# A change to a kernel

A Trainium2 kernel in raw Bass. Each change is traced through the code before it is run; then its result is given, and at the end why.

## The inputs

From the reference program:

~~~python
kernel_name = 'mk_macaron_d1_jaxref_r8_4761d8'
_drawn_inputs = setup_inputs
def setup_inputs(seed: int=0):
    np.random.seed(seed)
    _w = jnp.asarray
    def _L0_attn_setup():
        import jax, jax.numpy as jnp
        import numpy as np
        B, S, D = (2, 256, 256)
        H = 16
        HD = D // H
        key = jax.random.key(seed)
        ks = jax.random.split(key, 6)
        s = 1.0 / np.sqrt(D)
        return {'inputs': jax.random.normal(ks[0], (B, S, D), dtype=jnp.float32), 'w_q': jax.random.normal(ks[1], (D, D), dtype=jnp.float32) * s, 'w_k': jax.random.normal(ks[2], (D, D), dtype=jnp.float32) * s, 'w_v': jax.random.normal(ks[3], (D, D), dtype=jnp.float32) * s, 'w_o': jax.random.normal(ks[4], (D, D), dtype=jnp.float32) * s, 'b_o': jax.random.normal(ks[5], (D,), dtype=jnp.float32) * 0.02}
    _L0_attn_in = _L0_attn_setup()
    def _L0_ffn_setup():
        import jax, jax.numpy as jnp
        import numpy as np
        NUM_EXPERTS = 8
        TOP_K = 2
        key = jax.random.key(seed)
        ks = jax.random.split(key, 5)
        B, L, D, H = (2, 256, 256, 512)
        return {'layer_input': jax.random.normal(ks[0], (B, L, D), jnp.float32), 'router_weight': jax.random.normal(ks[1], (NUM_EXPERTS, D), jnp.float32) * 0.02, 'w_in': jax.random.normal(ks[2], (NUM_EXPERTS, 2 * H, D), jnp.float32) * 0.02, 'w_out': jax.random.normal(ks[3], (NUM_EXPERTS, D, H), jnp.float32) * 0.02, 'bias': jax.random.normal(ks[4], (D,), jnp.float32) * 0.02}
    _L0_ffn_in = _L0_ffn_setup()
    _d = {'L0_attn_inputs': _L0_attn_in['inputs'], 'L0_attn_w_q': _L0_attn_in['w_q'], 'L0_attn_w_k': _L0_attn_in['w_k'], 'L0_attn_w_v': _L0_attn_in['w_v'], 'L0_attn_w_o': _L0_attn_in['w_o'], 'L0_attn_b_o': _L0_attn_in['b_o'], 'L0_ffn_router_weight': _L0_ffn_in['router_weight'], 'L0_ffn_w_in': _L0_ffn_in['w_in'], 'L0_ffn_w_out': _L0_ffn_in['w_out'], 'L0_ffn_bias': _L0_ffn_in['bias']}
    _x0 = _d['L0_attn_inputs']
    _d['L0_attn_inputs'] = jax.random.normal(jax.random.fold_in(jax.random.key(seed), 1), (4, 256, 256), dtype=_x0.dtype)
    del _x0
    return _d
def setup_inputs(seed=0):
    import zlib
    import numpy as np
    out = dict(_drawn_inputs(seed))
    spreads = {}
    factors = {'L0_attn_b_o': 2.732,
     'L0_ffn_router_weight': 3.912,
     'L0_ffn_w_in': 3.387,
     'L0_ffn_w_out': 3.394}
    for name, (base, spread) in spreads.items():
        noise = np.random.default_rng([zlib.crc32(name.encode()), seed]).standard_normal(out[name].shape)
        drawn = base * np.exp(spread * noise) if base else spread * noise
        out[name] = jnp.asarray(drawn.astype(out[name].dtype))
    for name, factor in factors.items():
        out[name] = (out[name] * factor).astype(out[name].dtype)
    return out
~~~

## The kernel

This version passes the check below. Parts that the changes do not touch are left out, as marked.

~~~python
from contextlib import ExitStack
import numpy as np
import concourse.bass as bass
from concourse import mybir
ALU = mybir.AluOpType
ACT = mybir.ActivationFunctionType
F32 = mybir.dt.float32
F16 = mybir.dt.float16
BF16 = mybir.dt.bfloat16
I32 = mybir.dt.int32
F32R = mybir.dt.float32r
AX_X = mybir.AxisListType.X
P = 128
BATCH, SEQ, D = 4, 256, 256
T = BATCH * SEQ
TILES = T // P
DK = D // P
E, TOPK, H = 8, 2, 512
HK = H // P
HEADS, HD = 16, 16
HPC = P // HD
VW = HD + 1
BLOCKS = (TOPK * T + E * (P - 1)) // P
EVEN, ODD = (BLOCKS + 1) // 2, BLOCKS // 2
PAIRS = TOPK * TILES
NEG = -1.0e30
AHEAD = 4
PEELED = 3
LOOPED = (BLOCKS - 2 - PEELED) // 2
AFTER = PEELED + 2 * LOOPED
STAGES = 3
CONSTS = 20
TPAIRS = TILES // 2
EPS = 1e-5
def build(nc, x_in, wq_in, wk_in, wv_in, wo_in, bo_in, wr_in, win_in, wout_in, bias_in, out):
    with ExitStack() as ctx:
        def sb(name, shape, dt=F32):
            return ctx.enter_context(nc.sbuf_tensor(name, shape, dt))
        def sem(name):
            return ctx.enter_context(nc.semaphore(name))
        bank = [ctx.enter_context(nc.psum_tensor(f"bank{i}", [P, 512], F32)) for i in range(8)]
        xn_dram = nc.dram_tensor("xn_scratch", (T, D), F32, kind="Internal").ap()
        y_dram = nc.dram_tensor("y_scratch", (TOPK * T + BLOCKS * P, D), F32, kind="Internal").ap()
        w_hi = sb("w_hi", [P, E, DK, 2 * H], F32R)
        w_lo = sb("w_lo", [P, E, DK, 2 * H], F32R)
        w_out = sb("w_out", [P, E, HK, D])
        xT_hi = [sb(f"xT_hi{u}", [P, DK, P], F32R) for u in range(2)]
        xT_lo = [sb(f"xT_lo{u}", [P, DK, P], F32R) for u in range(2)]
        arena = sb("arena", [P, 2560 + TOPK * TILES * D])
        def view(base, at, shape, dt=F32, names="abc"):
            words = int(np.prod(shape)) * (1 if dt in (F32, I32) else 2) // (1 if dt in (F32, I32) else 4)
            v = base[:, at:at + words]
            if dt != F32:
                v = v.bitcast(dt)
            if len(shape) > 1:
                dims = names[:len(shape)]
                v = v.rearrange(f"p ({' '.join(dims)}) -> p {' '.join(dims)}", **dict(zip(dims[1:], shape[1:])))
            return v, at + words
        w_out_words = w_out[:, :, :, :].rearrange("p e c d -> p (e c d)")
        free_experts = E - 2 * STAGES
        stage = [view(w_out_words, (free_experts + 2 * i) * HK * D, [DK, 2 * H])[0] for i in range(STAGES)]
        xn, at = view(arena, 0, [TILES, D])
        xnT, at = view(arena, at, [DK, T])
# ... lines 64 to 66 left out
        qT, at = view(arena, at, [DK, SEQ])
        kT, at = view(arena, at, [DK, SEQ])
        k_head = [None] * 4
        for i in range(4):
            k_head[i], at = view(arena, at, [SEQ])
        attn_w = [None] * 4
        at = 0
        for i in range(4):
            attn_w[i], at = view(w_out_words, at, [DK, D])
        wq, wk, wv, wo = attn_w
        v, at = view(w_out_words, at, [TILES, HEADS, VW])
        probs, probsT = [None] * 3, [None] * 2
        for i in range(3):
            probs[i], at = view(w_out_words, at, [3, P])
        for i in range(2):
            probsT[i], at = view(w_out_words, at, [3, P])
        ctxv, at = view(w_out_words, at, [2, HEADS, HD])
        ctxT, at = view(w_out_words, at, [DK, SEQ])
        xb, y = [None] * 2, [None] * 2
        at = 0
# ... lines 87 to 89 left out
        sa, at = view(arena, at, [H])
        g, at = view(arena, at, [H])
        gT, at = view(arena, at, [HK, P])
        y_in, at = view(arena, at, [TOPK, TILES, D])
# ... lines 94 to 96 left out
        ident = sb("ident", [P, P])
        ident_b = sb("ident_b", [P, P], BF16)
        neg_mask = sb("neg_mask", [P, P], BF16)
        before = sb("before", [P, P], F16)
# ... lines 101 to 108 left out
        head_mask = sb("head_mask", [P, HPC])
# ... lines 110 to 131 left out
        placed = sb("placed", [P, TOPK, TILES, E])
# ... lines 133 to 144 left out
        neg_max = [sb(f"neg_max{u}", [P, 2]) for u in range(4)]
        inv_sum = sb("inv_sum", [P, 2, HEADS])
        x_loaded = [sem(f"x_loaded{i}") for i in range(TPAIRS)]
        small_loaded = sem("small_loaded")
        attn_w_loaded = sem("attn_w_loaded")
# ... lines 150 to 187 left out
        ones_ready = sem("ones_ready")
        v_done = sem("v_done")
        v_ready = sem("v_ready")
        q_done = sem("q_done")
        k_done = sem("k_done")
        q_ready = sem("q_ready")
        k_ready = sem("k_ready")
        k_head_ready = sem("k_head_ready")
        scores_done = sem("scores_done")
        max_done = sem("max_done")
        probs_ready = sem("probs_ready")
        probsT_done = sem("probsT_done")
        probsT_even = sem("probsT_even")
        probsT_odd = sem("probsT_odd")
        pv_done = sem("pv_done")
        inv_ready = sem("inv_ready")
        ctx_ready = sem("ctx_ready")
        ctxT_done = sem("ctxT_done")
        ctxT_ready = sem("ctxT_ready")
        o_done = sem("o_done")
        attn_added = sem("attn_added")
        block = ctx.enter_context(nc.Block())
        def after_first(f, j, n):
            return f or not isinstance(j, int) or j >= n
        def bc(ap, axis, shape):
            return ap.unsqueeze(axis).to_broadcast(shape)
# ... lines 214 to 218 left out
        def _(sp):
            for i in range(TPAIRS):
                rows = slice(2 * i, 2 * i + 2)
                sp.dma_start(x[:, rows, :], x_rows[:, rows, :]).then_inc(x_loaded[i], 16)
            sp.dma_start(wr[:, :, :], wr_in.rearrange("(k p) e -> p k e", p=P)).then_inc(small_loaded, 16)
            sp.dma_start(bias_half[:, :], bias_in.partition_broadcast(P)).then_inc(small_loaded, 16)
            sp.dma_start(bo[:, :], bo_in.partition_broadcast(P)).then_inc(small_loaded, 16)
            def load_w_out(first, last):
                sp.dma_start(w_out[:, first:last, :, :],
                             wout_in[first:last].rearrange("e (k p) n -> p (e k) n", p=P)).then_inc(wout_loaded, 16)
            def split(e):
                sp.wait_ge(w_hi_ready, e + 1)
# ... lines 231 to 262 left out
        def _(pool):
# ... lines 264 to 296 left out
            def inverse_root(phase):
                for i in range(TPAIRS):
                    pool.wait_ge(var_ready, TPAIRS * phase + i + 1)
                    two = slice(2 * i, 2 * i + 2)
                    pool.tensor_tensor(rstd[:, two], var_eps[:, two], minus_half[:, two], ALU.pow).then_inc(rstd_ready, 1)
# ... lines 302 to 305 left out
            def add_bias(phase, b):
                pool.wait_ge(xn_ready, TILES * (phase + 1))
                pool.tensor_tensor(x[:, :, :], x[:, :, :], bc(b[:, :], 1, [P, TILES, D]), ALU.add)\
                    .then_inc(bias_added, 1)
# ... lines 310 to 320 left out
            def ffn(f):
                inverse_root(2 * f)
                if f == 0:
                    for e in range(E):
                        split_back(e)
                pool.wait_ge(plan_ready, f + 1)
                pool.wait_ge(xn_stored, 16 * (f + 1))
                if f:
                    for i in range(TPAIRS):
                        pool.wait_ge(y_loaded[i], 16 * TOPK)
                for j in range(AHEAD):
                    gather(f, j)
                for j in range(BLOCKS):
                    if j + AHEAD < BLOCKS:
                        gather(f, j + AHEAD)
                    scatter(f, j)
                    if j == 2:
                        add_bias(2 * f, bias_half)
# ... lines 339 to 341 left out
            pool.wait_ge(attn_w_loaded, 64)
            pool.memset(v[:, :, :, HD:VW], 1.0).then_inc(ones_ready, 1)
            with pool.Fori(0, BATCH) as b:
                pool.wait_ge(k_ready, b + 1)
                for h in range(HEADS):
                    if h >= 4:
                        pool.wait_ge(scores_done, b * HEADS + (h - 3))
                    pool.tensor_tensor(k_head[h % 4][:, :], kT[:, h // HPC, :],
                                       head_mask[:, h % HPC:h % HPC + 1].to_broadcast([P, SEQ]), ALU.mult).then_inc(k_head_ready, 1)
            ffn(1)
        @block.scalar
        def _(act):
# ... lines 354 to 359 left out
            def split_front(e):
                act.wait_ge(stage_loaded[e % STAGES], 16 * (e // STAGES + 1))
                act.activation(w_hi[:, e, :, :], stage[e % STAGES][:, :, :], ACT.Copy).then_inc(w_hi_ready, 1)
            def copy_xT(f, j, u):
                act.wait_ge(xT_in_psum, f * BLOCKS + j + 1)
# ... lines 365 to 384 left out
            def ffn(f):
# ... lines 386 to 401 left out
                copy_xT(f, 1, 1)
                def body(j, u, of_parity, silu_next=True, copy_next=True):
                    if silu_next:
                        silu(f, j + 1, 1 - u)
                    copy_gT(f, j)
                    if copy_next:
                        copy_xT(f, j + 2, u)
                    copy_y(f, j, u, of_parity + base[u])
# ... lines 410 to 418 left out
            for t in range(TILES):
                act.wait_ge(v_done, t + 1)
                act.activation(v[:, t, :, 0:HD], bank[t % 3][:, 0:D].rearrange("p (h d) -> p h d", h=HEADS), ACT.Copy)\
                    .then_inc(v_ready, 1)
            with act.Fori(0, BATCH) as b:
                act.wait_ge(q_done, b + 1)
                act.activation(qT[:, :, :], bank[7][:, :].rearrange("p (k t) -> p k t", k=DK), ACT.Copy,
                               scale=1.0 / SEQ ** 0.5).then_inc(q_ready, 1)
                for t in range(HEADS + 2):
                    if t < HEADS:
                        act.wait_ge(max_done, b * HEADS + (t + 1))
                        if t >= 3:
                            act.wait_ge(probsT_done, b * HEADS + (t - 2))
                        act.activation(probs[t % 3][:, 0, :], bank[t % 3][:, 0:P], ACT.Exp,
                                       bias=neg_max[t % 4][:, 0:1])
                        act.activation(probs[t % 3][:, 1:3, :], bank[t % 3][:, P:3 * P].rearrange("p (k t) -> p k t", k=2),
                                       ACT.Exp, bias=neg_max[t % 4][:, 1:2]).then_inc(probs_ready, 1)
                    if t >= 2 and t % 2:
                        h = t - 2
                        act.wait_ge(probsT_done, b * HEADS + (h + 1))
                        if h >= 2:
                            act.wait_ge(pv_done, b * HEADS + (h - 1))
                        act.activation(probsT[1][:, :, :], bank[4][:, 0:3 * P].rearrange("p (k t) -> p k t", k=3),
                                       ACT.Copy).then_inc(probsT_odd, 1)
                act.wait_ge(ctxT_done, b + 1)
                act.activation(ctxT[:, :, :], bank[7][:, :].rearrange("p (k t) -> p k t", k=DK), ACT.Copy)\
                    .then_inc(ctxT_ready, 1)
            ffn(1)
        @block.vector
        def _(dve):
            steps = [0]
            def then(ins):
                steps[0] += 1
                ins.then_inc(route_step, 1)
                dve.wait_ge(route_step, steps[0])
            def measure(phase, i):
# ... lines 455 to 460 left out
                then(dve.bn_aggr(mv[:, 2 * i + 1, :], stats[:, 2 * i + 1, :]))
                dve.tensor_scalar(var_eps[:, two], mv[:, two, 1], EPS, None, ALU.add).then_inc(var_ready, 1)
            def scale(phase, i):
                dve.wait_ge(rstd_ready, TPAIRS * phase + i + 1)
                for t in (2 * i, 2 * i + 1):
                    dve.tensor_scalar(xn[:, t, :], x[:, t, :], mv[:, t, 0:1], rstd[:, t:t + 1], ALU.subtract, ALU.mult)\
                        .then_inc(xn_ready, 1)
            def normalise(phase, before=None):
                for i in range(TPAIRS + 1):
                    if i < TPAIRS:
                        if before:
                            before(i)
                        measure(phase, i)
                    if i >= 1 and phase != 1:
                        scale(phase, i - 1)
                if phase == 1:
                    for i in range(TPAIRS):
                        scale(phase, i)
# ... lines 479 to 569 left out
            def ffn(f):
                route(f)
                copy_xT_low(f, 0, 0)
                copy_xT_low(f, 1, 1)
                gated(f, 0, 0)
                def body(j, u, gate_next=True, copy_next=True):
                    if copy_next:
                        copy_xT_low(f, j + 2, u)
                    if gate_next:
                        gated(f, j + 1, 1 - u)
                for j in range(PEELED):
                    body(j, j % 2)
                with dve.Fori(0, LOOPED) as i:
                    for u in range(2):
                        body(i * 2 + (PEELED + u), (PEELED + u) % 2)
                for j in range(AFTER, BLOCKS):
                    body(j, j % 2, j + 1 < BLOCKS, j + 2 < BLOCKS)
                dve.wait_ge(bias_added, 2 * f + 1)
# ... lines 588 to 591 left out
            with dve.Fori(0, BATCH) as b:
                dve.wait_ge(k_done, b + 1)
                dve.tensor_copy(kT[:, :, :], bank[3][:, :].rearrange("p (k t) -> p k t", k=DK)).then_inc(k_ready, 1)
                for t in range(HEADS + 2):
                    if t < HEADS:
                        dve.wait_ge(scores_done, b * HEADS + (t + 1))
                        if t >= 4:
                            dve.wait_ge(probs_ready, b * HEADS + (t - 3))
                        dve.tensor_reduce(neg_max[t % 4][:, 0:1], bank[t % 3][:, 0:P], AX_X, ALU.max, negate=True)
                        dve.tensor_reduce(neg_max[t % 4][:, 1:2], bank[t % 3][:, P:3 * P], AX_X, ALU.max, negate=True)\
                            .then_inc(max_done, 1)
                    if t >= 2 and t % 2 == 0:
                        h = t - 2
                        dve.wait_ge(probsT_done, b * HEADS + (h + 1))
                        if h >= 2:
                            dve.wait_ge(pv_done, b * HEADS + (h - 1))
                        dve.tensor_copy(probsT[0][:, :, :], bank[3][:, 0:3 * P].rearrange("p (k t) -> p k t", k=3))\
                            .then_inc(probsT_even, 1)
                dve.wait_ge(pv_done, b * HEADS + HEADS)
                for qt in range(2):
                    cv = bank[5 + qt][:, 0:HEADS * VW].rearrange("p (h w) -> p h w", w=VW)
                    ins = dve.reciprocal(inv_sum[:, qt, :], cv[:, :, HD])
                ins.then_inc(inv_ready, 1)
                dve.wait_ge(inv_ready, b + 1)
                for qt in range(2):
                    cv = bank[5 + qt][:, 0:HEADS * VW].rearrange("p (h w) -> p h w", w=VW)
                    ins = dve.tensor_tensor(ctxv[:, qt, :, :], cv[:, :, 0:HD], bc(inv_sum[:, qt, :], 2, [P, HEADS, HD]),
                                            ALU.mult)
                ins.then_inc(ctx_ready, 1)
                dve.wait_ge(o_done, b + 1)
                rows = x[:, bass.ds(b * 2, 2), :]
                dve.tensor_tensor(rows, rows, bank[5][:, :].rearrange("p (q d) -> p q d", q=2), ALU.add)\
                    .then_inc(attn_added, 1)
            dve.wait_ge(attn_added, BATCH)
            normalise(2)
# ... lines 627 to 630 left out
        def _(pe):
            def turn(phase):
                for pair in range(TILES // 2):
# ... lines 634 to 636 left out
                    for k in range(DK):
                        for i in range(2):
                            at = k * 256 + i * P
                            last = pe.transpose(bank[pair % 2][:, at:at + P], xn[:, 2 * pair + i, k * P:(k + 1) * P],
                                                ident[:, :])
                    last.then_inc(xnT_in_psum, 1)
            def route(f):
                for i in range(TILES):
# ... lines 645 to 707 left out
            def ffn(f):
# ... lines 709 to 718 left out
                pe.wait_ge(wout_loaded, 16 * (1 + STAGES) + 16 * f * E // 2)
                def body(j, u, of_parity, project_next=True, turn_next=True):
                    if project_next:
                        project(f, j + 1, 1 - u, 0)
# ... lines 723 to 737 left out
            turn(1)
            pe.wait_ge(attn_w_loaded, 64)
            pe.wait_ge(xnT_ready, 8)
            for t in range(TILES):
                if t >= 3:
                    pe.wait_ge(v_ready, t - 2)
                for k in range(DK):
                    last = pe.matmul(bank[t % 3][:, 0:D], xnT[:, k, t * P:(t + 1) * P], wv[:, k, :], start=(k == 0),
                                     stop=(k == DK - 1))
                last.then_inc(v_done, 1)
            pe.wait_ge(v_ready, TILES)
            pe.wait_ge(ones_ready, 1)
            with pe.Fori(0, BATCH) as b:
                for w, to, signal in ((wq, bank[7], q_done), (wk, bank[3], k_done)):
                    for c in range(DK):
                        for k in range(DK):
                            last = pe.matmul(to[:, c * SEQ:(c + 1) * SEQ], w[:, k, c * P:(c + 1) * P],
                                             xnT[:, k, bass.ds(b * SEQ, SEQ)], start=(k == 0), stop=(k == DK - 1))
                    last.then_inc(signal, 1)
                pe.wait_ge(q_ready, b + 1)
                for t in range(HEADS + 3):
                    if t < HEADS:
                        c = t // HPC
                        s = bank[t % 3]
                        pe.wait_ge(k_head_ready, b * HEADS + (t + 1))
                        if t >= 3:
                            pe.wait_ge(probs_ready, b * HEADS + (t - 2))
                        pe.matmul(s[:, 0:P], qT[:, c, 0:P], k_head[t % 4][:, 0:P], start=True, stop=False)
                        pe.matmul(s[:, 0:P], ident_b[:, :], neg_mask[:, :], start=False, stop=True)
                        pe.matmul(s[:, P:3 * P], qT[:, c, P:SEQ], k_head[t % 4][:, :], start=True, stop=False)
                        pe.matmul(s[:, 2 * P:3 * P], ident_b[:, :], neg_mask[:, :], start=False, stop=True)\
                            .then_inc(scores_done, 1)
                    if 2 <= t < HEADS + 2:
                        h = t - 2
                        pe.wait_ge(probs_ready, b * HEADS + (h + 1))
                        if h < 2:
                            pe.wait_ge(k_ready, b + 1)
                        if h >= 2:
                            pe.wait_ge(probsT_odd if h % 2 else probsT_even, b * (HEADS // 2) + h // 2)
                        for i in range(3):
                            last = pe.transpose(bank[3 + h % 2][:, i * P:(i + 1) * P], probs[h % 3][:, i, :], ident[:, :])
                        last.then_inc(probsT_done, 1)
                    if t >= 3:
                        h = t - 3
                        pr = probsT[h % 2]
                        if h % 2:
                            pe.wait_ge(probsT_odd, b * (HEADS // 2) + h // 2 + 1)
                        else:
                            pe.wait_ge(probsT_even, b * (HEADS // 2) + h // 2 + 1)
                        at = slice(h * VW, (h + 1) * VW)
                        v0, v1 = v[:, bass.ds(b * 2, 1), h, :], v[:, bass.ds(b * 2 + 1, 1), h, :]
                        pe.matmul(bank[5][:, at], pr[:, 0, :], v0, start=True, stop=True)
                        pe.matmul(bank[6][:, at], pr[:, 1, :], v0, start=True, stop=False)
                        pe.matmul(bank[6][:, at], pr[:, 2, :], v1, start=False, stop=True).then_inc(pv_done, 1)
                pe.wait_ge(ctx_ready, b + 1)
                for c in range(DK):
                    for qt in range(2):
                        heads = ctxv[:, qt, c * HPC:(c + 1) * HPC, :].rearrange("p h d -> p (h d)")
                        last = pe.transpose(bank[7][:, c * SEQ + qt * P:c * SEQ + (qt + 1) * P], heads, ident[:, :])
                last.then_inc(ctxT_done, 1)
                pe.wait_ge(ctxT_ready, b + 1)
                for qt in range(2):
                    for c in range(DK):
                        last = pe.matmul(bank[5][:, qt * D:(qt + 1) * D], ctxT[:, c, qt * P:(qt + 1) * P], wo[:, c, :],
                                         start=(c == 0), stop=(c == DK - 1))
                last.then_inc(o_done, 1)
            ffn(1)
def kernel(**inputs):
    import concourse.bacc as bacc
    from concourse.bass_utils import run_bass_kernel_spmd
    def lay(name, turned=False):
        a = np.asarray(inputs[name])
        return np.ascontiguousarray(np.swapaxes(a, -1, -2) if turned else a)
# ... lines 811 to 823 left out
    ins = [nc.dram_tensor(f"in_{n}", a.shape, F32, kind="ExternalInput").ap() for n, a in arrays.items()]
    out = nc.dram_tensor("out", (BATCH, SEQ, D), F32, kind="ExternalOutput").ap()
# ... lines 826 to 828 left out
~~~

## The check

Each version is built for the chip and then run in the instruction-level simulator with its race detector on. The run must end, and the outputs must be finite and agree with the reference within bounds. A version can fail by a data race, a semaphore race, a deadlock, NaN or inf, wrong values, a read of memory that it has not written, or a refusal by the build. The simulator fills memory that was never written with NaN and refuses most reads of bytes that still belong to an earlier tile. The race detector takes semaphore waits and drains, with what follows from them, as order. Queue order serves between TensorE's matmuls and transposes, except in the row-tile case below; on another engine it does not order a compute instruction's write after an earlier compute instruction's read, whatever the distance. It also counts as data races, when nothing orders them, two engines on one PSUM bank and 32-partition quadrant, reads included; two matmuls from different row tiles of one tiling mode into one bank and quadrant; and two Pool instructions in which different Q7 cores both read or both write the same 16 partitions, the cores being counted from each operand's start partition. A wait on an engine's compute instruction covers its earlier compute instructions. Most reads of SBUF or PSUM bytes last written under another tensor's name are refused, padding included.

## Change 1, to the kernel above

~~~diff
--- before.py
+++ after.py
@@ -19,7 +19,9 @@
 HK = H // P
 HEADS, HD = 16, 16
 HPC = P // HD
-VW = HD + 1
+HPAIRS = HEADS // 2
+CPAIRS = HPC // 2
+SLAG = 2
 BLOCKS = (TOPK * T + E * (P - 1)) // P
 EVEN, ODD = (BLOCKS + 1) // 2, BLOCKS // 2
 PAIRS = TOPK * TILES
@@ -30,6 +32,10 @@
 AFTER = PEELED + 2 * LOOPED
 STAGES = 3
 CONSTS = 20
+KSLOTS = 2
+VBANK = (0, 1, 3, 4)
+CHUNK_STEP = (0, 3)
+TURN_STEP, OUT_STEP = 5, 6
 TPAIRS = TILES // 2
 EPS = 1e-5
 def build(nc, x_in, wq_in, wk_in, wv_in, wo_in, bo_in, wr_in, win_in, wout_in, bias_in, out):
@@ -43,12 +49,28 @@
         y_dram = nc.dram_tensor("y_scratch", (TOPK * T + BLOCKS * P, D), F32, kind="Internal").ap()
         w_hi = sb("w_hi", [P, E, DK, 2 * H], F32R)
         w_lo = sb("w_lo", [P, E, DK, 2 * H], F32R)
+        with ExitStack() as attn_room:
+            def attn_sb(name, shape, dt=F32):
+                return attn_room.enter_context(nc.sbuf_tensor(name, shape, dt))
+            wq, wk, wv, wo = [attn_sb(name, [P, DK, D]) for name in ("wq", "wk", "wv", "wo")]
+            v = attn_sb("v", [P, TILES, HEADS, 2 * HD], F32R)
+            k_head = [attn_sb(f"k_head{u}", [P, 2, 2, SEQ], F32R) for u in range(KSLOTS)]
         w_out = sb("w_out", [P, E, HK, D])
+        ctxT = wv
         xT_hi = [sb(f"xT_hi{u}", [P, DK, P], F32R) for u in range(2)]
         xT_lo = [sb(f"xT_lo{u}", [P, DK, P], F32R) for u in range(2)]
+        q_hi, q_lo = xT_hi, xT_lo
+        with ExitStack() as attn_room:
+            pT_hi = [attn_sb(f"pT_hi{u}", [P, 3, P], F32R) for u in range(2)]
+            pT_lo = [attn_sb(f"pT_lo{u}", [P, 3, P], F32R) for u in range(2)]
+            ctxv = attn_sb("ctxv", [P, 2, HEADS, HD])
+            attn_sb("xnT_place", [P, DK, T])
+            probs = [attn_sb(f"probs{u}", [P, 2, 3, P]) for u in range(2)]
+            k_hi = attn_sb("k_hi", [P, DK, SEQ], F32R)
+            k_lo = attn_sb("k_lo", [P, DK, SEQ], F32R)
         arena = sb("arena", [P, 2560 + TOPK * TILES * D])
         def view(base, at, shape, dt=F32, names="abc"):
-            words = int(np.prod(shape)) * (1 if dt in (F32, I32) else 2) // (1 if dt in (F32, I32) else 4)
+            words = int(np.prod(shape)) // (1 if dt in (F32, F32R) else 2)
             v = base[:, at:at + words]
             if dt != F32:
                 v = v.bitcast(dt)
@@ -64,24 +86,6 @@
         row_hot, at_hot = view(arena, at, [PAIRS, P], F16)
         blk_hot, at_hot = view(arena, at_hot, [PAIRS, BLOCKS])
         blk_pair, at_hot = view(arena, at_hot, [PAIRS, BLOCKS], F16)
-        qT, at = view(arena, at, [DK, SEQ])
-        kT, at = view(arena, at, [DK, SEQ])
-        k_head = [None] * 4
-        for i in range(4):
-            k_head[i], at = view(arena, at, [SEQ])
-        attn_w = [None] * 4
-        at = 0
-        for i in range(4):
-            attn_w[i], at = view(w_out_words, at, [DK, D])
-        wq, wk, wv, wo = attn_w
-        v, at = view(w_out_words, at, [TILES, HEADS, VW])
-        probs, probsT = [None] * 3, [None] * 2
-        for i in range(3):
-            probs[i], at = view(w_out_words, at, [3, P])
-        for i in range(2):
-            probsT[i], at = view(w_out_words, at, [3, P])
-        ctxv, at = view(w_out_words, at, [2, HEADS, HD])
-        ctxT, at = view(w_out_words, at, [DK, SEQ])
         xb, y = [None] * 2, [None] * 2
         at = 0
         for i in range(2):
@@ -142,7 +146,9 @@
         past = sb("past", [P, BLOCKS, E])
         block_expert_f = sb("block_expert_f", [P, BLOCKS])
         block_expert = sb("block_expert", [P, BLOCKS], I32)
-        neg_max = [sb(f"neg_max{u}", [P, 2]) for u in range(4)]
+        neg_max = [sb(f"neg_max{u}", [P, 2, 2]) for u in range(2)]
+        row_sum = placed[:, :, :, :].rearrange("p k i e -> p (k i e)")\
+            .rearrange("p (b q h) -> p b q h", b=BATCH, q=2)
         inv_sum = sb("inv_sum", [P, 2, HEADS])
         x_loaded = [sem(f"x_loaded{i}") for i in range(TPAIRS)]
         small_loaded = sem("small_loaded")
@@ -185,22 +191,22 @@
         y_done = sem("y_done")
         y_copied = sem("y_copied")
         scattered = [sem(f"scattered{u}") for u in range(2)]
-        ones_ready = sem("ones_ready")
         v_done = sem("v_done")
+        v_hi_ready = sem("v_hi_ready")
         v_ready = sem("v_ready")
-        q_done = sem("q_done")
-        k_done = sem("k_done")
-        q_ready = sem("q_ready")
-        k_ready = sem("k_ready")
+        qk_done = sem("qk_done")
+        qk_hi_ready = sem("qk_hi_ready")
+        qk_ready = sem("qk_ready")
         k_head_ready = sem("k_head_ready")
         scores_done = sem("scores_done")
         max_done = sem("max_done")
         probs_ready = sem("probs_ready")
         probsT_done = sem("probsT_done")
-        probsT_even = sem("probsT_even")
-        probsT_odd = sem("probsT_odd")
+        pT_hi_ready = sem("pT_hi_ready")
+        pT_lo_ready = sem("pT_lo_ready")
         pv_done = sem("pv_done")
         inv_ready = sem("inv_ready")
+        sum_ready = sem("sum_ready")
         ctx_ready = sem("ctx_ready")
         ctxT_done = sem("ctxT_done")
         ctxT_ready = sem("ctxT_ready")
@@ -209,6 +215,14 @@
         block = ctx.enter_context(nc.Block())
         def after_first(f, j, n):
             return f or not isinstance(j, int) or j >= n
+        def reach(eng, signal, count):
+            if not isinstance(count, int) or count > 0:
+                eng.wait_ge(signal, count)
+        def sweep(eng, step):
+            step(0, False, True)
+            with eng.Fori(1, BATCH) as b:
+                step(b, True, True)
+            step(BATCH, True, False)
         def bc(ap, axis, shape):
             return ap.unsqueeze(axis).to_broadcast(shape)
         x_rows = x_in.rearrange("b (j p) d -> p (b j) d", p=P)
@@ -339,15 +353,24 @@
             ffn(0)
             inverse_root(1)
             add_bias(1, bo)
-            pool.wait_ge(attn_w_loaded, 64)
-            pool.memset(v[:, :, :, HD:VW], 1.0).then_inc(ones_ready, 1)
-            with pool.Fori(0, BATCH) as b:
-                pool.wait_ge(k_ready, b + 1)
-                for h in range(HEADS):
-                    if h >= 4:
-                        pool.wait_ge(scores_done, b * HEADS + (h - 3))
-                    pool.tensor_tensor(k_head[h % 4][:, :], kT[:, h // HPC, :],
-                                       head_mask[:, h % HPC:h % HPC + 1].to_broadcast([P, SEQ]), ALU.mult).then_inc(k_head_ready, 1)
+            def mask_keys(b, s):
+                g = b * HPAIRS + (s - SLAG)
+                p = (s - SLAG) % HPAIRS
+                c = p // CPAIRS
+                pool.wait_ge(qk_ready, (b * HPAIRS + (s - SLAG - p)) // HPAIRS * DK + c + 1 if isinstance(b, int)
+                             else b * DK + (c + 1 - (DK if s < SLAG else 0)))
+                reach(pool, scores_done, g + (1 - KSLOTS))
+                for hh in range(2):
+                    h = 2 * p + hh
+                    for part, k in enumerate((k_hi, k_lo)):
+                        ins = pool.tensor_tensor(k_head[s % KSLOTS][:, part, hh, :], k[:, c, :].bitcast(F32),
+                                                 head_mask[:, h % HPC:h % HPC + 1].to_broadcast([P, SEQ]), ALU.mult)
+                ins.then_inc(k_head_ready, 1)
+            def step(b, old, new):
+                for s in range(HPAIRS):
+                    if old if s < SLAG else new:
+                        mask_keys(b, s)
+            sweep(pool, step)
             ffn(1)
         @block.scalar
         def _(act):
@@ -416,33 +439,51 @@
                     body(j, j % 2, j // 2, j + 1 < BLOCKS, j + 2 < BLOCKS)
             ffn(0)
             turn_out(1)
-            for t in range(TILES):
-                act.wait_ge(v_done, t + 1)
-                act.activation(v[:, t, :, 0:HD], bank[t % 3][:, 0:D].rearrange("p (h d) -> p h d", h=HEADS), ACT.Copy)\
-                    .then_inc(v_ready, 1)
-            with act.Fori(0, BATCH) as b:
-                act.wait_ge(q_done, b + 1)
-                act.activation(qT[:, :, :], bank[7][:, :].rearrange("p (k t) -> p k t", k=DK), ACT.Copy,
-                               scale=1.0 / SEQ ** 0.5).then_inc(q_ready, 1)
-                for t in range(HEADS + 2):
-                    if t < HEADS:
-                        act.wait_ge(max_done, b * HEADS + (t + 1))
-                        if t >= 3:
-                            act.wait_ge(probsT_done, b * HEADS + (t - 2))
-                        act.activation(probs[t % 3][:, 0, :], bank[t % 3][:, 0:P], ACT.Exp,
-                                       bias=neg_max[t % 4][:, 0:1])
-                        act.activation(probs[t % 3][:, 1:3, :], bank[t % 3][:, P:3 * P].rearrange("p (k t) -> p k t", k=2),
-                                       ACT.Exp, bias=neg_max[t % 4][:, 1:2]).then_inc(probs_ready, 1)
-                    if t >= 2 and t % 2:
-                        h = t - 2
-                        act.wait_ge(probsT_done, b * HEADS + (h + 1))
-                        if h >= 2:
-                            act.wait_ge(pv_done, b * HEADS + (h - 1))
-                        act.activation(probsT[1][:, :, :], bank[4][:, 0:3 * P].rearrange("p (k t) -> p k t", k=3),
-                                       ACT.Copy).then_inc(probsT_odd, 1)
-                act.wait_ge(ctxT_done, b + 1)
-                act.activation(ctxT[:, :, :], bank[7][:, :].rearrange("p (k t) -> p k t", k=DK), ACT.Copy)\
-                    .then_inc(ctxT_ready, 1)
+            def chunk(b, c):
+                act.wait_ge(qk_done, b * DK + (c + 1))
+                reach(act, scores_done, b * HPAIRS + (CPAIRS * (c + 1) - HPAIRS))
+                act.activation(q_hi[c][:, :, :], bank[7][:, 0:SEQ].rearrange("p (q t) -> p q t", q=2), ACT.Copy, scale=1.0 / SEQ ** 0.5)
+                act.activation(k_hi[:, c, :], bank[7][:, SEQ:2 * SEQ], ACT.Copy).then_inc(qk_hi_ready, 1)
+            def exps(b, s):
+                g = b * HPAIRS + (s - SLAG)
+                p, u = (s - SLAG) % HPAIRS, s % 2
+                batch = b if s >= SLAG else b - 1
+                act.wait_ge(max_done, g + 1)
+                reach(act, probsT_done, g * 2 - 2)
+                for hh in range(2):
+                    h = 2 * p + hh
+                    at = 2 * P * u + P * hh
+                    act.activation(probs[u][:, hh, 0, :], bank[2][:, at:at + P], ACT.Exp, bias=neg_max[u][:, 0, hh:hh + 1],
+                                   accum_out=row_sum[:, bass.ds(batch, 1), 0, h:h + 1])
+                    act.activation(probs[u][:, hh, 1:3, :],
+                                   bank[u][:, hh * SEQ:(hh + 1) * SEQ].rearrange("p (k t) -> p k t", k=2), ACT.Exp,
+                                   bias=neg_max[u][:, 1, hh:hh + 1],
+                                   accum_out=row_sum[:, bass.ds(batch, 1), 1, h:h + 1]).then_inc(probs_ready, 1)
+            def high(b, s):
+                g = b * HPAIRS + (s - SLAG - 1)
+                for hh in range(2):
+                    act.wait_ge(probsT_done, g * 2 + (hh + 1))
+                    reach(act, pv_done, g * 2 + (hh - 1))
+                    act.activation(pT_hi[hh][:, :, :], bank[3 + hh][:, 0:3 * P].rearrange("p (k t) -> p k t", k=3),
+                                   ACT.Copy).then_inc(pT_hi_ready, 1)
+            def step(b, old, new):
+                for s in range(HPAIRS):
+                    if new and s in CHUNK_STEP:
+                        chunk(b, CHUNK_STEP.index(s))
+                    if s == 1 and not old:
+                        for t in range(TILES):
+                            act.wait_ge(v_done, t + 1)
+                            act.activation(v[:, t, :, 0:HD], bank[VBANK[t % 4]][:, 0:D].rearrange("p (h d) -> p h d", h=HEADS),
+                                           ACT.Copy).then_inc(v_hi_ready, 1)
+                    if old and s == TURN_STEP:
+                        act.wait_ge(ctxT_done, b)
+                        act.activation(ctxT[:, :, :], bank[7][:, :].rearrange("p (k t) -> p k t", k=DK), ACT.Copy)\
+                            .then_inc(ctxT_ready, 1)
+                    if old if s < SLAG else new:
+                        exps(b, s)
+                    if old if s < SLAG + 1 else new:
+                        high(b, s)
+            sweep(act, step)
             ffn(1)
         @block.vector
         def _(dve):
@@ -589,39 +630,69 @@
             ffn(0)
             normalise(1, before=lambda i: add_rows(0, i))
             dve.wait_ge(bias_added, 2)
-            with dve.Fori(0, BATCH) as b:
-                dve.wait_ge(k_done, b + 1)
-                dve.tensor_copy(kT[:, :, :], bank[3][:, :].rearrange("p (k t) -> p k t", k=DK)).then_inc(k_ready, 1)
-                for t in range(HEADS + 2):
-                    if t < HEADS:
-                        dve.wait_ge(scores_done, b * HEADS + (t + 1))
-                        if t >= 4:
-                            dve.wait_ge(probs_ready, b * HEADS + (t - 3))
-                        dve.tensor_reduce(neg_max[t % 4][:, 0:1], bank[t % 3][:, 0:P], AX_X, ALU.max, negate=True)
-                        dve.tensor_reduce(neg_max[t % 4][:, 1:2], bank[t % 3][:, P:3 * P], AX_X, ALU.max, negate=True)\
-                            .then_inc(max_done, 1)
-                    if t >= 2 and t % 2 == 0:
-                        h = t - 2
-                        dve.wait_ge(probsT_done, b * HEADS + (h + 1))
-                        if h >= 2:
-                            dve.wait_ge(pv_done, b * HEADS + (h - 1))
-                        dve.tensor_copy(probsT[0][:, :, :], bank[3][:, 0:3 * P].rearrange("p (k t) -> p k t", k=3))\
-                            .then_inc(probsT_even, 1)
-                dve.wait_ge(pv_done, b * HEADS + HEADS)
+            def chunk(b, c):
+                dve.wait_ge(qk_hi_ready, b * DK + (c + 1))
+                dve.scalar_tensor_tensor(q_lo[c][:, :, :], bank[7][:, 0:SEQ].rearrange("p (q t) -> p q t", q=2),
+                                         1.0 / SEQ ** 0.5, q_hi[c][:, :, :].bitcast(F32),
+                                         ALU.mult, ALU.subtract)
+                dve.tensor_tensor(k_lo[:, c, :], bank[7][:, SEQ:2 * SEQ], k_hi[:, c, :].bitcast(F32), ALU.subtract)\
+                    .then_inc(qk_ready, 1)
+            def maxima(b, s):
+                g = b * HPAIRS + (s - SLAG)
+                u = s % 2
+                dve.wait_ge(scores_done, g + 1)
+                reach(dve, probs_ready, g * 2 - 2)
+                dve.tensor_reduce(neg_max[u][:, 0, :], bank[2][:, 2 * P * u:2 * P * (u + 1)].rearrange("p (h k) -> p h k", h=2),
+                                  AX_X, ALU.max, negate=True)
+                dve.tensor_reduce(neg_max[u][:, 1, :], bank[u][:, :].rearrange("p (h k) -> p h k", h=2),
+                                  AX_X, ALU.max, negate=True).then_inc(max_done, 1)
+            def low(b, s):
+                g = b * HPAIRS + (s - SLAG - 1)
+                for hh in range(2):
+                    dve.wait_ge(pT_hi_ready, g * 2 + (hh + 1))
+                    dve.tensor_tensor(pT_lo[hh][:, :, :], bank[3 + hh][:, 0:3 * P].rearrange("p (k t) -> p k t", k=3),
+                                      pT_hi[hh][:, :, :].bitcast(F32), ALU.subtract).then_inc(pT_lo_ready, 1)
+            def divide(b):
+                sums = row_sum[:, bass.ds(b - 1, 1), :, :].rearrange("p o q h -> p (o q) h")
+                dve.wait_ge(pv_done, b * HEADS)
+                dve.reciprocal(inv_sum[:, :, :], sums).then_inc(inv_ready, 1)
                 for qt in range(2):
-                    cv = bank[5 + qt][:, 0:HEADS * VW].rearrange("p (h w) -> p h w", w=VW)
-                    ins = dve.reciprocal(inv_sum[:, qt, :], cv[:, :, HD])
-                ins.then_inc(inv_ready, 1)
-                dve.wait_ge(inv_ready, b + 1)
+                    cv = bank[5 + qt][:, :].rearrange("p (h w) -> p h w", w=2 * HD)
+                    dve.tensor_copy(ctxv[:, qt, :, :], cv[:, :, HD:2 * HD]).then_inc(sum_ready, 1)
+                dve.wait_ge(sum_ready, b * 4 - 2)
                 for qt in range(2):
-                    cv = bank[5 + qt][:, 0:HEADS * VW].rearrange("p (h w) -> p h w", w=VW)
-                    ins = dve.tensor_tensor(ctxv[:, qt, :, :], cv[:, :, 0:HD], bc(inv_sum[:, qt, :], 2, [P, HEADS, HD]),
-                                            ALU.mult)
+                    cv = bank[5 + qt][:, :].rearrange("p (h w) -> p h w", w=2 * HD)
+                    dve.tensor_tensor(ctxv[:, qt, :, :], cv[:, :, 0:HD], ctxv[:, qt, :, :], ALU.add).then_inc(sum_ready, 1)
+                dve.wait_ge(inv_ready, b)
+                dve.wait_ge(sum_ready, b * 4)
+                for qt in range(2):
+                    ins = dve.tensor_tensor(ctxv[:, qt, :, :], ctxv[:, qt, :, :],
+                                            bc(inv_sum[:, qt, :], 2, [P, HEADS, HD]), ALU.mult)
                 ins.then_inc(ctx_ready, 1)
-                dve.wait_ge(o_done, b + 1)
-                rows = x[:, bass.ds(b * 2, 2), :]
-                dve.tensor_tensor(rows, rows, bank[5][:, :].rearrange("p (q d) -> p q d", q=2), ALU.add)\
+            def add_attention(b):
+                dve.wait_ge(o_done, b)
+                rows = x[:, bass.ds(b * 2 - 2, 2), :]
+                dve.tensor_tensor(rows, rows, bank[7][:, :].rearrange("p (q d) -> p q d", q=2), ALU.add)\
                     .then_inc(attn_added, 1)
+            def step(b, old, new):
+                for s in range(HPAIRS):
+                    if new and s in CHUNK_STEP:
+                        chunk(b, CHUNK_STEP.index(s))
+                    if s == 1 and not old:
+                        for t in range(TILES):
+                            dve.wait_ge(v_hi_ready, t + 1)
+                            dve.tensor_tensor(v[:, t, :, HD:2 * HD],
+                                              bank[VBANK[t % 4]][:, 0:D].rearrange("p (h d) -> p h d", h=HEADS),
+                                              v[:, t, :, 0:HD].bitcast(F32), ALU.subtract).then_inc(v_ready, 1)
+                    if old if s < SLAG else new:
+                        maxima(b, s)
+                    if old and s == SLAG + 1:
+                        divide(b)
+                    if old if s < SLAG + 1 else new:
+                        low(b, s)
+                    if old and s == OUT_STEP:
+                        add_attention(b)
+            sweep(dve, step)
             dve.wait_ge(attn_added, BATCH)
             normalise(2)
             ffn(1)
@@ -738,69 +809,91 @@
             turn(1)
             pe.wait_ge(attn_w_loaded, 64)
             pe.wait_ge(xnT_ready, 8)
-            for t in range(TILES):
-                if t >= 3:
-                    pe.wait_ge(v_ready, t - 2)
-                for k in range(DK):
-                    last = pe.matmul(bank[t % 3][:, 0:D], xnT[:, k, t * P:(t + 1) * P], wv[:, k, :], start=(k == 0),
-                                     stop=(k == DK - 1))
-                last.then_inc(v_done, 1)
-            pe.wait_ge(v_ready, TILES)
-            pe.wait_ge(ones_ready, 1)
-            with pe.Fori(0, BATCH) as b:
-                for w, to, signal in ((wq, bank[7], q_done), (wk, bank[3], k_done)):
-                    for c in range(DK):
-                        for k in range(DK):
-                            last = pe.matmul(to[:, c * SEQ:(c + 1) * SEQ], w[:, k, c * P:(c + 1) * P],
-                                             xnT[:, k, bass.ds(b * SEQ, SEQ)], start=(k == 0), stop=(k == DK - 1))
-                    last.then_inc(signal, 1)
-                pe.wait_ge(q_ready, b + 1)
-                for t in range(HEADS + 3):
-                    if t < HEADS:
-                        c = t // HPC
-                        s = bank[t % 3]
-                        pe.wait_ge(k_head_ready, b * HEADS + (t + 1))
-                        if t >= 3:
-                            pe.wait_ge(probs_ready, b * HEADS + (t - 2))
-                        pe.matmul(s[:, 0:P], qT[:, c, 0:P], k_head[t % 4][:, 0:P], start=True, stop=False)
-                        pe.matmul(s[:, 0:P], ident_b[:, :], neg_mask[:, :], start=False, stop=True)
-                        pe.matmul(s[:, P:3 * P], qT[:, c, P:SEQ], k_head[t % 4][:, :], start=True, stop=False)
-                        pe.matmul(s[:, 2 * P:3 * P], ident_b[:, :], neg_mask[:, :], start=False, stop=True)\
-                            .then_inc(scores_done, 1)
-                    if 2 <= t < HEADS + 2:
-                        h = t - 2
-                        pe.wait_ge(probs_ready, b * HEADS + (h + 1))
-                        if h < 2:
-                            pe.wait_ge(k_ready, b + 1)
-                        if h >= 2:
-                            pe.wait_ge(probsT_odd if h % 2 else probsT_even, b * (HEADS // 2) + h // 2)
-                        for i in range(3):
-                            last = pe.transpose(bank[3 + h % 2][:, i * P:(i + 1) * P], probs[h % 3][:, i, :], ident[:, :])
-                        last.then_inc(probsT_done, 1)
-                    if t >= 3:
-                        h = t - 3
-                        pr = probsT[h % 2]
-                        if h % 2:
-                            pe.wait_ge(probsT_odd, b * (HEADS // 2) + h // 2 + 1)
-                        else:
-                            pe.wait_ge(probsT_even, b * (HEADS // 2) + h // 2 + 1)
-                        at = slice(h * VW, (h + 1) * VW)
-                        v0, v1 = v[:, bass.ds(b * 2, 1), h, :], v[:, bass.ds(b * 2 + 1, 1), h, :]
-                        pe.matmul(bank[5][:, at], pr[:, 0, :], v0, start=True, stop=True)
-                        pe.matmul(bank[6][:, at], pr[:, 1, :], v0, start=True, stop=False)
-                        pe.matmul(bank[6][:, at], pr[:, 2, :], v1, start=False, stop=True).then_inc(pv_done, 1)
-                pe.wait_ge(ctx_ready, b + 1)
-                for c in range(DK):
-                    for qt in range(2):
-                        heads = ctxv[:, qt, c * HPC:(c + 1) * HPC, :].rearrange("p h d -> p (h d)")
-                        last = pe.transpose(bank[7][:, c * SEQ + qt * P:c * SEQ + (qt + 1) * P], heads, ident[:, :])
-                last.then_inc(ctxT_done, 1)
-                pe.wait_ge(ctxT_ready, b + 1)
-                for qt in range(2):
-                    for c in range(DK):
-                        last = pe.matmul(bank[5][:, qt * D:(qt + 1) * D], ctxT[:, c, qt * P:(qt + 1) * P], wo[:, c, :],
-                                         start=(c == 0), stop=(c == DK - 1))
-                last.then_inc(o_done, 1)
+            def chunk(b, c):
+                reach(pe, qk_ready, b * DK + c)
+                for w, to in ((wq, 0), (wk, SEQ)):
+                    for k in range(DK):
+                        last = pe.matmul(bank[7][:, to:to + SEQ], w[:, k, c * P:(c + 1) * P], xnT[:, k, bass.ds(b * SEQ, SEQ)],
+                                         start=(k == 0), stop=(k == DK - 1))
+                last.then_inc(qk_done, 1)
+            def values():
+                for t in range(TILES):
+                    reach(pe, v_ready, t - 3)
+                    for k in range(DK):
+                        last = pe.matmul(bank[VBANK[t % 4]][:, 0:D], xnT[:, k, t * P:(t + 1) * P], wv[:, k, :],
+                                         start=(k == 0), stop=(k == DK - 1))
+                    last.then_inc(v_done, 1)
+                pe.wait_ge(v_ready, TILES)
+            def scores(b, s):
+                g = b * HPAIRS + (s - SLAG)
+                c, u = (s - SLAG) % HPAIRS // CPAIRS, s % 2
+                keys = k_head[s % KSLOTS]
+                pe.wait_ge(k_head_ready, g + 1)
+                reach(pe, probs_ready, g * 2 - 2)
+                head = bank[2][:, 2 * P * u:2 * P * (u + 1)].rearrange("p (h k) -> p h k", h=2)
+                tail = bank[u][:, :].rearrange("p (h k) -> p h k", h=2)
+                mask = bc(neg_mask[:, :], 1, [P, 2, P])
+                pe.matmul(head, q_hi[c][:, 0, :], keys[:, 0, :, 0:P], start=True, stop=False)
+                pe.matmul(head, q_hi[c][:, 0, :], keys[:, 1, :, 0:P], start=False, stop=False)
+                pe.matmul(head, q_lo[c][:, 0, :], keys[:, 0, :, 0:P], start=False, stop=False)
+                pe.matmul(head, ident_b[:, :], mask, start=False, stop=True)
+                for q, part in ((q_hi, 0), (q_hi, 1), (q_lo, 0)):
+                    pe.matmul(tail, q[c][:, 1, :], keys[:, part, :, :], start=(q is q_hi and part == 0), stop=False)
+                pe.matmul(tail[:, :, P:SEQ], ident_b[:, :], mask, start=False, stop=True).then_inc(scores_done, 1)
+            def turn_probs(b, s):
+                g = b * HPAIRS + (s - SLAG - 1)
+                for hh in range(2):
+                    pe.wait_ge(probs_ready, g * 2 + (hh + 1))
+                    reach(pe, pT_lo_ready, g * 2 + (hh - 1))
+                    for i in range(3):
+                        last = pe.transpose(bank[3 + hh][:, i * P:(i + 1) * P], probs[(s - 1) % 2][:, hh, i, :], ident[:, :])
+                    last.then_inc(probsT_done, 1)
+            def weigh(b, s):
+                g = b * HPAIRS + (s - SLAG - 2)
+                ago = s < SLAG + 2
+                for hh in range(2):
+                    h = 2 * ((s - SLAG - 2) % HPAIRS) + hh
+                    pe.wait_ge(pT_lo_ready, g * 2 + (hh + 1))
+                    wide, narrow = slice(2 * HD * h, 2 * HD * (h + 1)), slice(2 * HD * h, 2 * HD * h + HD)
+                    for i, (qt, kt) in enumerate(((0, 0), (1, 0), (1, 1))):
+                        rows = v[:, bass.ds(b * 2 + (kt - 2 * ago), 1), h, :]
+                        pe.matmul(bank[5 + qt][:, wide], pT_hi[hh][:, i, :], rows, start=(kt == 0), stop=False)
+                        last = pe.matmul(bank[5 + qt][:, narrow], pT_lo[hh][:, i, :],
+                                         v[:, bass.ds(b * 2 + (kt - 2 * ago), 1), h, 0:HD], start=False, stop=(kt == qt))
+                    last.then_inc(pv_done, 1)
+            def step(b, old, new):
+                for s in range(HPAIRS):
+                    if new and s in CHUNK_STEP:
+                        chunk(b, CHUNK_STEP.index(s))
+                    if s == 1 and not old:
+                        values()
+                    if old and s == TURN_STEP:
+                        pe.wait_ge(ctx_ready, b)
+                        if new:
+                            pe.wait_ge(qk_ready, b * DK + DK)
+                        for c in range(DK):
+                            for qt in range(2):
+                                heads = ctxv[:, qt, c * HPC:(c + 1) * HPC, :].rearrange("p h d -> p (h d)")
+                                last = pe.transpose(bank[7][:, c * SEQ + qt * P:c * SEQ + (qt + 1) * P], heads, ident[:, :])
+                        last.then_inc(ctxT_done, 1)
+                    if old and s == OUT_STEP:
+                        pe.wait_ge(ctxT_ready, b)
+                        for qt in range(2):
+                            for c in range(DK):
+                                last = pe.matmul(bank[7][:, qt * D:(qt + 1) * D], ctxT[:, c, qt * P:(qt + 1) * P], wo[:, c, :],
+                                                 start=(c == 0), stop=(c == DK - 1))
+                        last.then_inc(o_done, 1)
+                    if old if s < SLAG else new:
+                        scores(b, s)
+                    if old if s < SLAG + 2 else new:
+                        if old and s == SLAG + 2:
+                            pe.wait_ge(ctx_ready, b)
+                        weigh(b, s)
+                    if old if s < SLAG + 1 else new:
+                        turn_probs(b, s)
+                if old and new:
+                    pe.wait_ge(attn_added, b)
+            sweep(pe, step)
             ffn(1)
 def kernel(**inputs):
     import concourse.bacc as bacc
~~~

### Trace

1. The diff in order.
 - Constants: VW goes. HPAIRS=8, CPAIRS=4, SLAG=2, KSLOTS=2, VBANK=(0,1,3,4), CHUNK_STEP, TURN_STEP and OUT_STEP come in.
 - SBUF: wq, wk, wv, wo, v, k_head become tensors under w_out. pT_hi, pT_lo, ctxv, probs, k_hi, k_lo become tensors under arena. q_hi/q_lo alias xT_hi/xT_lo, and ctxT aliases wv. `view` changes its word formula.
 - neg_max is [P,2,2] in two slots; row_sum is a view of placed.
 - Semaphores: qk_*, v_hi_ready, pT_*, sum_ready replace the q/k/probsT ones.
 - Helpers `reach` and `sweep`.
 - Pool: mask_keys. ScalarE: chunk, exps, high. VectorE: chunk, maxima, low, divide, add_attention. TensorE: chunk, values, scores, turn_probs, weigh. Score tails use banks 0/1, score heads bank 2, turned probs banks 3/4, context 5/6, the value projections 0, 1, 3 and 4, the rest 7.

2. Do the overlays fit? First room: 4 x 2048 + 16384 + 2 x 4096 = 32768 B. w_out is 8*4*256*4 = 32768 B. Second room: 3072 + 3072 + 2048 + 8192 + 6144 + 4096 = 26624 B. arena is (2560+4096)*4 = 26624 B. xnT_place covers bytes 8192 to 16383, exactly xnT's words 2048 to 4095, so xnT survives under arena's name. `attn_sb` looks up `attn_room` when called, so the second block uses the second stack. The space closes.

3. Who writes the overlaid bytes first? pT_hi lies over xn. ScalarE writes it after probsT_done, which TensorE raises after the transposes of `turn(1)`, so xn has been read. v is written after v_done, k_head after qk_ready; both follow `pe.wait_ge(attn_w_loaded, 64)`. The loads themselves, and the later reload of w_out, are in left-out SP lines, so nothing is claimed about them. On the way out, `dve.wait_ge(attn_added, BATCH)` follows o_done and with it all attention work of TensorE.

4. Does row_sum fit placed? 2*8*8 = 128 = 4*2*16. Each accumulator output is one column per partition, written by ScalarE before the head's probs_ready; `divide` reads it after pv_done, which follows probs_ready through TensorE. Ordered.

5. Do the pipelined counts agree? mask_keys for g=0: int b=0, s=2, p=0, c=0 gives qk_ready 1. For g=4, s=6, c=1 gives 2. For looped b and s=0 (p=6, c=1), it is b*2 + (2-2) = 2b, which the old batch's chunks supply. Context: weigh's last old pair is at s=3 and makes pv_done 16b; `divide` at s=3 waits for it, after `low` at s=2 supplied its pT_lo. At s=4 TensorE waits ctx_ready b before reusing banks 5/6. No cycle shows.

6. Accumulation flags. In weigh, `start=(kt == 0)` clears a whole bank's bits, but every earlier head in banks 5/6 is already complete, so only data that stays is left behind. Within one head, hi starts over 32 columns, lo adds on 16, and for qt=1 kt=1 adds again. In bank 2, the start for one half clears the other half's bits, and that half's group ended earlier in TensorE order. Values would be right.

7. Bank 7: TensorE's chunk waits `reach(pe, qk_ready, b * DK + c)`, after VectorE's last read. The turn at s=5 waits qk_ready 2b+2, the output matmuls wait ctxT_ready, and `pe.wait_ge(attn_added, b)` precedes the next batch. Banks 3/4: ScalarE reads, then VectorE after pT_hi_ready, then TensorE after pT_lo_ready. The values stage is likewise chained by v_hi_ready and v_ready. These close.

8. Bank 2 is the remaining one. Both slots live there: `head = bank[2][:, 2 * P * u:2 * P * (u + 1)]`, u = s % 2. Pair g occupies 1 KiB of it, pair g-1 the other 1 KiB. Is an access of pair g ordered after the reads of pair g-1?
 TensorE's scores(g) wait k_head_ready g+1 and probs_ready 2g-2. exps raises probs_ready twice a pair, so 2g-2 covers pairs 0 to g-2 only. That protects the same half, not the neighbouring one.
 First trips, b=0: scores(0) at s=2; scores(1) at s=3 has `reach(pe, probs_ready, 0)`, which emits no wait. VectorE's maxima(0) reads bank 2 columns 0 to 255 after scores_done 1, and exps(0) reads them after max_done 1. scores(1) writes columns 256 to 511.

9. Could another wait order them? k_head_ready 2 comes from mask_keys for g=1, whose `reach(pool, scores_done, 0)` also emits nothing. chunk(0,1) on TensorE at s=3 waits qk_ready 1, raised by VectorE's chunk(0,0) before maxima(0). turn_probs(0), which waits probs_ready 1 and 2, is issued after scores(1) in the same step. None reaches maxima(0) or exps(0).
 Middle trip, g=12 (b=1, s=6): probs_ready 22 covers pairs 0 to 10; turn_probs one step earlier waits for the same pair 10. Pool's wait is scores_done 11. Pair 11's reductions and exponentials stay unordered with scores(12)'s write. The last pair, g=31, has the same gap against pair 30.

10. A second pairing sits in the same bank. maxima(g) itself waits scores_done g+1 and probs_ready 2g-2, and reads one half where ScalarE's exps(g-1) reads the other; what orders the two is an earlier VectorE wait, pT_hi_ready in `low` one step before, or for g=1 qk_hi_ready 2 in `chunk`. The Trainium skill's PSUM page says that two engines in one bank and quadrant collide even at disjoint columns, reads against reads included, and that PSUM is to be guarded by bank and quadrant. All 128 partitions are involved in both accesses. The halves therefore do not separate them. Banks 0/1 alternate whole and do not have this problem.

11. New operands: VectorE's subtractions take one PSUM and one SBUF tensor; in `divide` the context is first copied to ctxv so the add has only one PSUM input, with sum_ready waits between. Pool touches SBUF only. TensorE's operands are paired F32 with F32, F32R with F32R and BF16 with BF16. No printed operand breaks a rule.

12. Weighing: the printed waits leave scores(g) unordered with the bank-2 reads of pair g-1 from g=1 on, whatever the schedule. Nothing earlier in the traced path fails on printed lines; the left-out loads and builder checks on accumulator or F32R operands carry a small residual risk. Forecast: a data race reported as a PSUM bank conflict in bank 2.

Verdict before the run: it fails with a data race (chance of passing: 9 in 100).

### Result

The version failed with a data race.

~~~text
PsumBankConflict: PSUM bank conflict (core 0): DVE READ(bank2) and the earlier PE WRITE(bank2) both use PSUM bank 2, partitions 0-31, and nothing orders them: the earlier instruction is PE instruction #622 and engine DVE is only synchronized with PE instructions through #614.
Prior Instruction I-3346 :  PE Matmult out=[dt.float32@bank2_set+256:[[512, 128], [1, 256]]] in=[dt.bfloat16@neg_mask_set:[[128, 128], [0, 2], [1, 128]], dt.bfloat16@ident_b_set:[[128, 128], [1, 128]]] start_tensor_calc=False stop_tensor_calc=True tile_size=(128, 128) tile_position=(0, 0) 
Current Instruction I-1826 : DVE TensorReduce wait:S[scores_done]>=1 out=[dt.float32@neg_max0_set:[[4, 128], [1, 2]]] in=[dt.float32@bank2_set:[[512, 128], [128, 2], [1, 128]]] op=AluOpType.max axis=AxisListType.X negate=True 
~~~

## Trying a fix

Steps 8 and 9 found this fault. Instruction #622 is the last `head` matmul of `scores(0, 3)`, writing bank2+256. The DVE reduction is pair 0's `maxima`, waiting only for scores_done 1, which covers PE through #614.

~~~diff
--- before.py
+++ after.py
@@ -830,5 +830,5 @@
                 keys = k_head[s % KSLOTS]
                 pe.wait_ge(k_head_ready, g + 1)
-                reach(pe, probs_ready, g * 2 - 2)
+                reach(pe, probs_ready, g * 2)
                 head = bank[2][:, 2 * P * u:2 * P * (u + 1)].rearrange("p (h k) -> p h k", h=2)
                 tail = bank[u][:, :].rearrange("p (h k) -> p h k", h=2)
~~~

With probs_ready 2g, pair g's writes follow every exponential of pair g-1, hence its reductions. `maxima(g)` follows through scores_done g+1. Pair g-1 needs probsT_done 2g-4, raised before `scores(g)`, and the context, chunk and output waits need only earlier TensorE work, so no cycle appears. Overlap between `scores(g)` and pair g-1's softmax is given up. The remaining risk is a hidden second fault, in left-out loads or numeric bounds. Chance of passing: 83 in 100.

The patched version passed the check.

The pass confirms the deadlock, overlay and numeric expectations for the simulator; the patched version was not run on a chip. The patch cures the bank 2 conflict with more order than needed: the tail matmuls in banks 0 and 1 now also wait for pair g-1, though they need only `g * 2 - 2`. For banks 0 and 1 that gives up an overlap that the alternating slots allowed; in bank 2 the overlap was itself the fault. No further place shows.

## Why change 1 failed

The deciding rule is bank × quadrant, not address: the Trainium skill's PSUM page states it, and the check applies it. Before the change each head's scores had a whole bank, `bank[t % 3]`, and TensorE waited for the exponentials of head t-3 before reuse.

A chip is exposed too: that page measured `PSUM_COLLISION` and wrong reads for overlapping accesses at disjoint columns. This kernel on a chip was not run.

The trace in hindsight. Step 8 decided it, with step 9 excluding the other waits.

Step 10's second pairing, `maxima` of pair g reading bank 2 beside `exps` of pair g-1, is no fault: VectorE's `low` one step earlier waits pT_hi_ready, which ScalarE's `high` raises behind `exps` of pair g-1, and for g=1 `chunk` waits qk_hi_ready 2, raised behind `exps` of pair 0. In the patched version `scores_done` g+1 also follows `probs_ready` 2g.

The pass of the patched version settles, for the simulator, the overlays of steps 2 and 3, whose loads rested on left-out SP lines, and the doubt of step 12 about the accumulator and F32R operands.

To carry over. When a change double-buffers PSUM by halves of one bank, check that every access to one half is ordered against every access by another engine to the other half in the same quadrants, reads against reads included, since bank and quadrant, not columns, decide a conflict.
